# A change to a kernel

A Trainium2 kernel in raw Bass. Each change is traced through the code before it is run; then its result is given, and at the end why.

## The inputs

From the reference program:

~~~python
kernel_name = 'mk_sandwich_d1_jaxref_r4_d6cbc8'
~~~

The reference program's inputs, by name, type and shape:

~~~text
L0_attn_x: float32 [4, 1024, 256]
L0_attn_W_in: float32 [512, 256]
L0_attn_conv_w: float32 [256, 3]
L0_attn_W_x: float32 [96, 256]
L0_attn_W_dt: float32 [256, 64]
L0_attn_b_dt: float32 [256]
L0_attn_A_log: float32 [256, 16]
L0_attn_D_param: float32 [256]
L0_attn_W_C: float32 [256, 16]
L0_attn_W_out: float32 [256, 256]
L0_ffn_gate_w: float32 [8, 256]
L0_ffn_W1: float32 [8, 256, 1024]
L0_ffn_b1: float32 [8, 1024]
L0_ffn_W2: float32 [8, 1024, 256]
L0_ffn_b2: float32 [8, 256]
L0_ffn_sW1: float32 [256, 1024]
L0_ffn_sb1: float32 [1024]
L0_ffn_sW2: float32 [1024, 256]
L0_ffn_sb2: float32 [256]
~~~

## The kernel

This version passes the check below. Parts that the changes do not touch are left out, as marked.

~~~python
import itertools
from contextlib import ExitStack
import concourse.bass as bass
from concourse import mybir
T, D, F, E, NB, TB = 4096, 256, 1024, 8, 4, 1024
NC, TC = 8, 512
NTOK = T // 128
ROWS = 256
NTILE = (2 * T + E * (ROWS - 1)) // ROWS
NCOL = NTILE * ROWS // 128
CI, CT, CO, CM8, CTH, CTI, CMH, CEP, CP, CR, CV = 0, 128, 256, 384, 392, 408, 448, 456, 457, 458, 586
CW = 650
AHEAD = 4
NA, NS = 6, 6
FIRST_POST, LAST_POST, LAST_PREP = 2, 27, 29
FILL = 6
def timetable():
    rows, use, posted, direct = [], itertools.count(), set(), set()
    def say(*row):
        rows.append(row)
    def normalised(kind, i, split):
        say("stats", kind, i)
        yield
        yield
        say("normal", kind, i, split)
        yield
        yield
    def crossed(step, i):
        g0, g1 = next(use), next(use)
        say(step, i, 0, g0)
        yield
        say(step, i, 1, g1)
        say(step + "_out", i, 0, g0)
        yield
        say(step + "_out", i, 1, g1)
        yield
# ... lines 37 to 78 left out
        say("u", i)
        yield
    def main(i):
        say("spread", i, 0)
        for k in range(AHEAD):
            say("decay", i, k)
        for k in range(32):
            if k + AHEAD < 32:
                say("decay", i, k + AHEAD)
            if k % 2 == 0 and k < 30:
                say("spread", i, k // 2 + 1)
            say("scan", i, k)
            yield
    def post(i):
        c0, c1, w0, w1 = (next(use) for _ in range(4))
        say("cmat", i, 0, c0)
        yield
        say("ymul", i, 0, c0)
        say("cmat", i, 1, c1)
        yield
        say("ymul", i, 1, c1)
        say("yadd", i, 0)
        yield
        say("yadd", i, 1)
        say("wout", i, 0, w0)
        yield
        say("wout", i, 1, w1)
        say("gated", i, 0, w0)
        yield
        say("gated", i, 1, w1)
        late = i == NC - 1
        yield from normalised(2, i, late)
        say("residual", i, late)
        yield
        yield from normalised(3, i, late)
        say("store_xn", i)
        yield from crossed("nT", i)
        g = next(use)
        say("logit", i, g)
        yield
        say("lg_out", i, g)
        posted.add(i)
        yield
    def second(i, q):
        g = next(use)
        for part in range(4):
            say("s2", i, q, part, g)
            yield True
        say("s2_out", i, q, g)
        yield
# ... lines 129 to 151 left out
    def part(side, n):
        for _ in range(n):
            next(side, None)
    def length(gen):
        n = sum(1 for _ in gen)
        rows.clear()
        posted.clear()
        return n
# ... lines 160 to 224 left out
def emptied(step, a):
    i, n = (*a, 0, 0)[:2]
    if step in ("xT", "nT", "xc", "z"):
        return step + "_out", 2 * i + n + 1
    if step in ("dtc", "bp"):
        return step + "_out", i + 1
    if step == "dt":
        return "dt_out", 4 * i + 2 * n + 2
    if step == "cmat":
        return "ymul", 2 * i + n + 1
    if step == "wout":
        return "gated", 2 * i + n + 1
    if step == "logit":
        return "lg_out", i + 1
    if step == "s1":
        return "s1_out", 8 * (2 * i + n) + a[2] + 2
    if step == "s2" and a[2] == 3:
        return "s2_out", 2 * (2 * i + n) + 2
def banks():
    where, turns, before, held, last, at = {}, {}, {}, set(), {}, -1
    taking = {"xT", "nT", "xc", "z", "dtc", "bp", "dt", "cmat", "wout", "logit", "s1", "s2"}
    giving = {"xT_out", "nT_out", "xc_out", "z_out", "dtc_out", "bp_out", "dt_out", "ymul", "gated", "lg_out",
              "s1_out", "s2_out"}
    for step, *a in PLAN:
        if step in taking and a[-1] not in where:
            g = a[-1]
            assert len(held) < NGEN
            at = (at + 1) % NGEN
            while at in held:
                at = (at + 1) % NGEN
            held.add(at)
            where[g], before[g] = at, last.get(at)
            turns[g] = turns[before[g]] + 1 if before[g] is not None else 1
            last[at] = g
        elif step in giving:
            held.discard(where[a[3] if step == "s1_out" else a[-1]])
    return where, turns, before, [last[i] for i in range(NGEN)]
NGEN = 5
PLAN = timetable()
EMPTIED = {row[-1]: e for row in PLAN if (e := emptied(row[0], row[1:]))}
BANK, TURN, BEFORE, LAST = banks()
APART = sum(row[0] == "s_gelu" for row in PLAN)
RT_SUB, RT_BOTH, RT_EXPERT, RT_POS, RT_IDG, RT_END = 2, 17, 36, 48, 63, 67
def tiles(kind):
    return 8 if kind == 4 else 4
def act_tiles(kind, split):
    if not split:
        return range(tiles(kind))
    return (0, 1, 4, 5) if kind == 4 else (0, 2)
def dve_tiles(kind):
    return (2, 3, 6, 7) if kind == 4 else (1, 3)
def build(nc, x, W_inT, conv_w, W_xT, W_dtT, b_dt, A_log, D_param, W_CT, W_outT, gate_wT,
          W1, b1, W2, b2, sW1, sb1, sW2, sb2, cst, sel, out):
    f32, bf16, i32, u32 = mybir.dt.float32, mybir.dt.bfloat16, mybir.dt.int32, mybir.dt.uint32
    ALU, ACT, AX = mybir.AluOpType, mybir.ActivationFunctionType, mybir.AxisListType
    x1_d = nc.dram_tensor("x1_d", [T, D], f32, kind="Internal").ap()
    xn_d = nc.dram_tensor("xn_d", [T, D], f32, kind="Internal").ap()
    sh_d = nc.dram_tensor("sh_d", [T, D], f32, kind="Internal").ap()
    z_d = nc.dram_tensor("z_d", [2 * T, D], f32, kind="Internal").ap()
    with ExitStack() as ctx:
        at = [nc.sbuf_base + -nc.sbuf_base % 32]
        def put(name, shape, dt=f32):
            n = 2 if dt == bf16 else 4
            for s in shape[1:]:
                n *= s
            a = nc.alloc_sbuf_tensor_at(name, shape, dt, offset=at[0]).ap()
            at[0] += n + -n % 32
            return a
        def sem(name):
            return ctx.enter_context(nc.semaphore(name))
        def rows8(a):
            return a.rearrange("(j p) d -> p j d", p=128)
        C = put("C", [128, CW])
        SEL = put("SEL", [96, 16], bf16)
# ... lines 299 to 309 left out
        nea = put("nea", [128, 2, 16])
# ... lines 311 to 316 left out
        wts = put("wts", [128, 2, NTOK])
        texp = put("texp", [128, NTILE], i32)
        idg = put("idg", [128, NCOL], i32)
        ids = put("ids", [128, NCOL], i32)
        stats = {k: put(f"stats{k}", [128, 8, 6]) for k in (1, 2, 3, 4)}
        mv = {k: put(f"mv{k}", [128, 8, 2]) for k in (1, 2, 3, 4)}
        rs = {k: [put(f"rs{k}{i}", [128, 8]) for i in range(2)] for k in (1, 2, 3, 4)}
        nm = {k: [put(f"nm{k}{i}", [128, 8]) for i in range(2)] for k in (1, 2, 3, 4)}
        edge = put("edge", [128, 2, 8])
        carry = put("carry", [128, 32])
        start = at[0]
        nT = [put(f"nT{i}", [128, 2, 512]) for i in range(3)]
        hT = [put(f"hT{i}", [128, 8, 256]) for i in range(2)]
        O = [put(f"O{i}", [128, 2, 256]) for i in range(2)]
        kept = at[0]
        Xr = [put(f"Xr{i}", [128, 2, 256]) for i in range(2)]
        hx, hxT = put("hx", [128, 256]), put("hxT", [128, 2, 8])
        xnb = put("xnb", [128, 4, 256])
        xcp = put("xcp", [128, 2, 514])
        btmp = [put(f"btmp{i}", [96, 512]) for i in range(2)]
        xnT = put("xnT", [128, 2, 512])
        spt = put("spt", [128, 2, 512])
        xs = [put(f"xs{i}", [128, 2, 512]) for i in range(2)]
        dts = [put(f"dts{i}", [128, 2, 512]) for i in range(2)]
        us = [put(f"us{i}", [128, 2, 512]) for i in range(2)]
        zs = [put(f"zs{i}", [128, 4, 256]) for i in range(2)]
        dcb = [put(f"dcb{i}", [80, 512]) for i in range(2)]
        bst = [put(f"bst{i}", [96, 512], bf16) for i in range(2)]
        A = [put(f"A{i}", [128, 512]) for i in range(NA)]
        S0 = [[put(f"Ssum{i}{c}", [128, 512]) for c in range(2)] for i in range(2)]
        S = [put(f"S{i}", [128, 512]) for i in range(NS)]
        yb = put("yb", [128, 2, 512])
        gb = put("gb", [128, 4, 256])
        nb = put("nb", [128, 4, 256])
        top = at[0]
        at[0] = kept
        XS = [(put(f"XX{i}", [128, 8, 256]), put(f"SS{i}", [128, 8, 256])) for i in range(NB)]
        at[0] = kept
        OHp = put("OHp", [128, 64, 128])
        OHq = put("OHq", [128, 64, NCOL])
# ... lines 357 to 371 left out
        G = [put(f"G{i}", [128, 2, 256]) for i in range(3)]
# ... lines 373 to 375 left out
        late = at[0]
        at[0] = start
        DG = [put(f"DG{i}", [128, 128]) for i in range((kept - start) // 512)]
        at[0] = late
        DG += [put(f"DG{i}", [128, 128]) for i in range(len(DG), 2 * NTOK)]
        at[0] = routed
        Z = [[put(f"Z{n}{k}", [128, 2, 256]) for k in range(2)] for n in range(16)]
        PSUM = ctx.enter_context(nc.psum_tensor("psum", [128, 8 * 512], f32))
        PS = [PSUM[:, 512 * i:512 * i + 512] for i in range(8)]
        BB, UB = PS[0:2], PS[2]
        full = [sem(f"full{i}") for i in range(NGEN)]
        got_x = [sem(f"got_x{i}") for i in range(2)]
        got_hx, got_c, got_wx, got_v, got_s = sem("got_hx"), sem("got_c"), sem("got_wx"), sem("got_v"), sem("got_s")
        wx_zero, nea_exp, nea_neg = sem("wx_zero"), sem("nea_exp"), sem("nea_neg")
        edge_mv, edge_n, edge_t, edge_tc, edge_x, edge_done = (
            sem(n) for n in ("edge_mv", "edge_normal", "edge_turned", "edge_copied", "edge_xc", "edge_done"))
        statd = {k: sem(f"stats{k}_done") for k in (1, 2, 3, 4)}
        rstd = {k: sem(f"rstd{k}_done") for k in (1, 2, 3, 4)}
        nmd = {k: sem(f"nm{k}_done") for k in (1, 2, 3, 4)}
        norma = {k: sem(f"normal{k}_by_act") for k in (1, 2, 3, 4)}
        normv = {k: sem(f"normal{k}_by_dve") for k in (1, 2, 3, 4)}
        xT_out, xc_out, z_out = sem("xT_out"), sem("xc_out"), sem("z_out")
        halo, conv, xs_done, zs_done = sem("halo"), sem("conv"), sem("xs_done"), sem("zs_done")
        dtc_out, bp_out, split = sem("dtc_out"), sem("bp_out"), sem("split")
        dt_out, softp, dt_done = sem("dt_out"), sem("softplus"), sem("dt_done")
        u0, u1 = sem("u0"), sem("u1")
        spread, decay, mult, scan, nsum = sem("spread"), sem("decay"), sem("mult"), sem("scan"), sem("nsum")
        carried = sem("carried")
        ymul, yadd, gated = sem("ymul"), sem("yadd"), sem("gated")
        x1p, x1v = sem("x1_by_pool"), sem("x1_by_dve")
        got_xr = [sem(f"got_xr{i}") for i in range(2)]
        st_x1, st_xn = sem("stored_x1"), sem("stored_xn")
        nT_out, lg_out = sem("nT_out"), sem("lg_out")
        s1_out, s_gelu, s2_out = sem("s1_out"), sem("s_gelu"), sem("s2_out")
        st_sh = [sem(f"stored_sh{i}") for i in range(2)]
        rt, rt_exp, rt_rank, rt_tab = sem("route"), sem("route_exp"), sem("route_rank"), sem("route_table")
        got_w = [sem(f"got_w{i}") for i in range(2)]
# ... lines 413 to 418 left out
        got_l = [sem(f"got_l{i}") for i in range(NB)]
        got_z = [sem(f"got_z{i}") for i in range(16)]
        comb = sem("combined")
        resd = sem("result")
        st_out = [sem(f"stored_out{i}") for i in range(4)]
        emptying = {"xT_out": xT_out, "nT_out": nT_out, "xc_out": xc_out, "z_out": z_out, "dtc_out": dtc_out,
                    "bp_out": bp_out, "dt_out": dt_out, "ymul": ymul, "gated": gated, "lg_out": lg_out,
                    "s1_out": s1_out, "s2_out": s2_out}
        def bank(g):
            return PS[3 + BANK[g]]
        def xrows(i):
            return x[i // 2][TC * (i % 2):TC * (i % 2) + TC, :]
        def split_at(kind):
            return {1: 0, 2: NC - 1, 3: NC - 1, 4: NB - 1}[kind]
        def act_normals(kind, i):
            return tiles(kind) * (i + 1) - (tiles(kind) // 2 if i >= split_at(kind) else 0)
        block = ctx.enter_context(nc.Block())
        @block.tensor
        def _(eng):
            def take(g):
                if BEFORE[g] is not None:
                    name, value = EMPTIED[BEFORE[g]]
                    eng.wait_ge(emptying[name], value)
                return bank(g)
            for step, *a in PLAN:
                if step == "xT":
# ... lines 445 to 457 left out
                    for j in range(4):
                        t = eng.transpose(ps[:, 128 * j:128 * j + 128], xnb[:, j, 128 * c:128 * c + 128], ident)
                    t.then_inc(full[BANK[g]], 1)
                elif step == "xc":
                    i, c, g = a
# ... lines 463 to 471 left out
                    for k in range(2):
                        t = eng.matmul(ps, wxz[:, k, 128 * c:128 * c + 128], xnT[:, k, :], start=k == 0, stop=k == 1)
                    t.then_inc(full[BANK[g]], 1)
                elif step == "z":
                    i, q, g = a
                    ps = take(g)
                    for j in range(2):
                        for k in range(2):
                            t = eng.matmul(ps[:, 256 * j:256 * j + 256],
                                           xnT[:, k, 128 * (2 * q + j):128 * (2 * q + j) + 128],
                                           wxz[:, k, 256:512], start=k == 0, stop=k == 1)
                    t.then_inc(full[BANK[g]], 1)
                elif step == "dtc":
                    i, g = a
# ... lines 486 to 489 left out
                    for k in range(2):
                        t = eng.matmul(ps[0:80, :], wx[:, k, 0:80], xs[i % 2][:, k, :], start=k == 0, stop=k == 1)
                    t.then_inc(full[BANK[g]], 1)
                elif step == "bp":
                    i, g = a
                    ps = take(g)
                    for k in range(2):
                        t = eng.matmul(ps[0:96, :], wx[:, k, 80:176], xs[i % 2][:, k, :], start=k == 0, stop=k == 1)
                    t.then_inc(full[BANK[g]], 1)
                elif step == "dt":
                    i, c, g = a
# ... lines 501 to 505 left out
                    eng.matmul(ps, wdc[0:64, 128 * c:128 * c + 128], dcb[i % 2][0:64, :],
                               start=True, stop=True).then_inc(full[BANK[g]], 1)
                elif step == "spread":
                    i, n = a
                    m = 16 * i + n
                    if n == 0:
                        eng.wait_ge(split, 5 * i + 5)
                        if i == 0:
                            eng.wait_ge(edge_done, 1)
                    if m >= 2:
                        eng.wait_ge(scan, 2 * (m - 1))
                    eng.matmul(BB[m % 2], SEL[:, n:n + 1].to_broadcast([96, 128]), bst[i % 2],
                               start=True, stop=True).then_inc(spread, 1)
                elif step == "cmat":
                    i, c, g = a
                    ps = take(g)
                    eng.matmul(ps, wdc[64:80, 128 * c:128 * c + 128], dcb[i % 2][64:80, :],
                               start=True, stop=True).then_inc(full[BANK[g]], 1)
                elif step == "wout":
                    i, q, g = a
# ... lines 526 to 528 left out
                    for j in range(2):
                        for k in range(2):
                            t = eng.matmul(ps[:, 256 * j:256 * j + 256],
                                           yb[:, k, 128 * (2 * q + j):128 * (2 * q + j) + 128],
                                           wout[:, k, :], start=k == 0, stop=k == 1)
                    t.then_inc(full[BANK[g]], 1)
                elif step == "nT":
                    i, c, g = a
# ... lines 537 to 541 left out
                    for j in range(4):
                        t = eng.transpose(ps[:, 128 * j:128 * j + 128], nb[:, j, 128 * c:128 * c + 128], ident)
                    t.then_inc(full[BANK[g]], 1)
                elif step == "logit":
                    i, g = a
                    ps = take(g)
                    eng.wait_ge(nT_out, 2 * i + 2)
                    for j in range(4):
                        for k in range(2):
                            t = eng.matmul(ps[:, 8 * j:8 * j + 8], nT[i % 3][:, k, 128 * j:128 * j + 128],
                                           wg[:, k, :], start=k == 0, stop=k == 1)
                    t.then_inc(full[BANK[g]], 1)
                elif step == "s1":
                    i, q, f, g = a
# ... lines 556 to 558 left out
                    for ff in range(2):
                        for k in range(2):
                            t = eng.matmul(ps[:, 256 * ff:256 * ff + 256],
                                           s1[:, k, 128 * (f + ff):128 * (f + ff) + 128],
                                           nT[i % 3][:, k, 256 * q:256 * q + 256], start=k == 0, stop=k == 1)
                    t.then_inc(full[BANK[g]], 1)
                elif step == "s2":
                    i, q, part, g = a
# ... lines 567 to 577 left out
                    if part == 3:
                        t.then_inc(full[BANK[g]], 1)
                elif step == "count":
                    eng.wait_ge(rt, RT_BOTH)
# ... lines 582 to 661 left out
        def _(eng):
            def into(kind, b, j):
                return {1: xnb, 2: gb, 3: nb, 4: XS[b % NB][1]}[kind][:, j, :]
            def of(kind, b, j):
                if kind == 4:
                    return PS[4 * (b % 2) + j // 2][:, 256 * (j % 2):256 * (j % 2) + 256]
                return {1: xnb, 2: gb, 3: gb}[kind][:, j, :]
            def scales(kind, b):
                eng.wait_ge(rstd[kind], b + 1)
                if b >= 2:
                    eng.wait_ge(norma[kind], act_normals(kind, b - 2))
                n = tiles(kind)
                eng.scalar_tensor_tensor(nm[kind][b % 2][:, 0:n], mv[kind][:, 0:n, 0], -1.0, rs[kind][b % 2][:, 0:n],
                                         ALU.mult, ALU.mult).then_inc(nmd[kind], 1)
            def apply(kind, b):
                eng.wait_ge(nmd[kind], b + 1)
                for j in dve_tiles(kind):
                    eng.tensor_scalar(into(kind, b, j), of(kind, b, j), rs[kind][b % 2][:, j:j + 1],
                                      nm[kind][b % 2][:, j:j + 1], ALU.mult, ALU.add).then_inc(normv[kind], 1)
            done = [0]
            def one(i):
                i.then_inc(rt, 1)
                done[0] += 1
                eng.wait_ge(rt, done[0])
            def over_e(v):
                return v.unsqueeze(2).to_broadcast([128, NTOK, 8])
            def over_j(v):
                return v.unsqueeze(1).to_broadcast([128, NTOK, 8])
            def best(oh, m):
                one(eng.reduce_max(m, pr, axis=AX.X))
                one(eng.tensor_tensor(eq, pr, over_e(m), ALU.is_equal))
                one(eng.tensor_tensor(eq, eq, over_j(iom8), ALU.mult))
                one(eng.tensor_reduce(ix, eq, axis=AX.X, op=ALU.min))
                one(eng.tensor_tensor(oh, over_e(ix), over_j(iom8), ALU.is_equal))
            eng.wait_ge(got_c, 48)
            for step, *a in PLAN:
                if step == "stats":
                    kind, b = a
                    n = tiles(kind)
                    if kind == 1 and b == 0:
# ... lines 702 to 706 left out
                        eng.tensor_scalar(rs[4][0][0:8, 0:1], mv[4][0:8, 0, 1:2], eps[0:8], None,
                                          ALU.add).then_inc(edge_mv, 1)
                    for j in range(n):
                        if kind == 1 and j % 2 == 0:
# ... lines 711 to 729 left out
                    eng.tensor_scalar(rs[kind][b % 2][:, 0:n], mv[kind][:, 0:n, 1], eps, None,
                                      ALU.add).then_inc(statd[kind], 1)
                elif step == "normal":
                    kind, b, both = a
                    if kind == 1 and b == 0:
                        eng.wait_ge(edge_mv, 4)
                        eng.scalar_tensor_tensor(nm[4][0][0:8, 0:1], mv[4][0:8, 0, 0:1], -1.0, rs[4][0][0:8, 0:1],
                                                 ALU.mult, ALU.mult).then_inc(edge_mv, 1)
                        eng.wait_ge(edge_mv, 5)
                        eng.tensor_scalar(hx[0:8, :], hx[0:8, :], rs[4][0][0:8, 0:1], nm[4][0][0:8, 0:1],
                                          ALU.mult, ALU.add).then_inc(edge_n, 1)
                    if kind != 4 or b == NB - 1:
                        if kind != 4:
# ... lines 743 to 750 left out
                elif step == "conv":
# ... lines 752 to 758 left out
                    n = 6 * i + 3 * c
                    eng.tensor_scalar(p, xcp[:, c, 1:513], cw[:, c, 1:2], None, ALU.mult).then_inc(conv, 1)
                    eng.wait_ge(conv, n + 1)
                    eng.scalar_tensor_tensor(p, xcp[:, c, 0:512], cw[:, c, 0:1], p, ALU.mult, ALU.add).then_inc(conv, 1)
                    eng.wait_ge(conv, n + 2)
                    eng.scalar_tensor_tensor(p, xcp[:, c, 2:514], cw[:, c, 2:3], p, ALU.mult, ALU.add).then_inc(conv, 1)
                elif step == "split":
                    i, = a
                    n = 5 * i
                    to = bst[i % 2]
                    eng.wait_ge(bp_out, i + 1)
                    eng.tensor_copy(to[0:96, :], btmp[0]).then_inc(split, 1)
                    eng.wait_ge(split, n + 1)
                    eng.tensor_tensor(btmp[1], btmp[0], to[0:96, :], ALU.subtract).then_inc(split, 1)
                    eng.wait_ge(split, n + 2)
                    eng.tensor_copy(to[0:64, :], btmp[1][0:64, :]).then_inc(split, 1)
                    eng.wait_ge(split, n + 3)
                    eng.tensor_tensor(btmp[0][0:32, :], btmp[1][0:32, :], to[0:32, :], ALU.subtract).then_inc(split, 1)
                    eng.wait_ge(split, n + 4)
                    eng.tensor_copy(to[0:32, :], btmp[0][0:32, :]).then_inc(split, 1)
                elif step == "dt_sum":
                    i, = a
                    eng.wait_ge(softp, 2 * i + 2)
                    eng.scalar_tensor_tensor(dts[i % 2], spt, 1e-5, dts[i % 2], ALU.add, ALU.add).then_inc(dt_done, 1)
                elif step == "u":
                    i, = a
                    eng.wait_ge(dt_done, i + 1)
                    eng.wait_ge(xs_done, 2 * i + 2)
                    eng.tensor_tensor(us[i % 2][:, 0, :], dts[i % 2][:, 0, :], xs[i % 2][:, 0, :],
                                      ALU.mult).then_inc(u0, 1)
                elif step == "scan":
                    i, k = a
                    n, c, m = k // 2, k % 2, 32 * i + k
                    bb = BB[(m // 2) % 2]
                    if k == 0:
                        eng.wait_ge(u0, i + 1)
                    elif k == 1:
                        eng.wait_ge(u1, i + 1)
                    if c == 0:
                        eng.wait_ge(spread, m // 2 + 1)
                    bu = bb if c else UB
                    eng.tensor_tensor(bu, us[i % 2][:, c, :], bb, ALU.mult).then_inc(mult, 1)
                    eng.wait_ge(mult, m + 1)
                    eng.wait_ge(decay, m + 1)
                    if n:
                        s = 30 * i + k - 2
                        to = S[s % NS]
                        if s >= NS:
                            eng.wait_ge(nsum, s - NS + 1)
                    else:
                        to = S0[i % 2][c]
                    if i % 2:
                        if k == 0:
                            eng.wait_ge(carried, 32 * (i // 2 + 1))
                        first = carry[:, k:k + 1]
                    else:
                        first = 0.0
                    eng.tensor_tensor_scan(to, A[m % NA], bu, first, ALU.mult, ALU.add).then_inc(scan, 1)
                elif step == "ymul":
                    i, c, g = a
                    eng.wait_ge(nsum, 30 * i + 29 + c)
                    eng.wait_ge(full[BANK[g]], TURN[g])
                    eng.tensor_tensor(yb[:, c, :], S0[i % 2][c], bank(g), ALU.mult).then_inc(ymul, 1)
                elif step == "yadd":
                    i, c = a
                    eng.wait_ge(ymul, 2 * i + c + 1)
                    eng.scalar_tensor_tensor(yb[:, c, :], xs[i % 2][:, c, :], Dp[:, c:c + 1], yb[:, c, :],
                                             ALU.mult, ALU.add).then_inc(yadd, 1)
                elif step == "gated":
                    i, q, g = a
                    if q == 0:
                        eng.wait_ge(zs_done, i + 1)
                        if i:
                            eng.wait_ge(st_x1, 16 * i)
                            eng.wait_ge(norma[3], act_normals(3, i - 1))
                    eng.wait_ge(full[BANK[g]], TURN[g])
                    eng.tensor_tensor(gb[:, 2 * q:2 * q + 2, :], zs[i % 2][:, 2 * q:2 * q + 2, :],
                                      bank(g).rearrange("p (j d) -> p j d", j=2), ALU.mult).then_inc(gated, 1)
                elif step == "residual":
                    i, late = a
                    if late:
                        for q in range(2):
# ... lines 841 to 844 left out
                            eng.tensor_tensor(gb[:, 2 * q:2 * q + 2, :], Xr[r % 2], gb[:, 2 * q:2 * q + 2, :],
                                              ALU.add).then_inc(x1v, 1)
                elif step == "s2_out":
                    i, q, g = a
# ... lines 849 to 851 left out
                    if n >= 2:
                        eng.wait_ge(st_sh[n % 2], 16 * (n // 2))
                    eng.wait_ge(full[BANK[g]], TURN[g])
                    for j in range(2):
                        eng.tensor_tensor(O[n % 2][:, j, :], sb2t, bank(g)[:, 256 * j:256 * j + 256],
                                          ALU.add).then_inc(s2_out, 1)
                elif step == "top2":
                    eng.wait_ge(lg_out, NC)
# ... lines 860 to 922 left out
                elif step == "turn":
                    n, = a
                    eng.wait_ge(turned, n + 1)
                    if n >= 2:
                        m = 4 * (n - 2) + 3
                        eng.wait_ge(h_full[m % 3], m // 3 + 1)
                    eng.tensor_copy(xT[n % 2], PS[n % 2].rearrange("p (c t) -> p c t", c=2)).then_inc(xT_done, 1)
                elif step == "down":
                    n, = a
# ... lines 932 to 935 left out
                    for j in range(2):
                        eng.tensor_tensor(y[n % 3][:, j, :], bb2[n % 2], PS[6 + n % 2][:, 256 * j:256 * j + 256],
                                          ALU.add).then_inc(y_done, 1)
                elif step == "diagonal":
                    n, = a
# ... lines 941 to 943 left out
                    for m in range(2 * n, min(2 * n + 2, 2 * NTOK)):
                        eng.tensor_scalar(DG[m], ident, wts[:, m % 2, m // 2:m // 2 + 1], None,
                                          ALU.mult).then_inc(diag, 1)
                elif step == "result":
                    b, = a
                    XX, SS = XS[b]
                    for hh in range(4):
# ... lines 951 to 954 left out
                        else:
                            eng.wait_ge(norma[4], 8 * b + 2 * hh + 2)
                        eng.tensor_tensor(XX[:, sl, :], XX[:, sl, :], SS[:, sl, :], ALU.add).then_inc(resd, 1)
        @block.scalar
        def _(eng):
            def exp_ln():
                eng.preload_act_table_set("natural_log_exp_and_others")
            def evacuate(g):
                eng.wait_ge(full[BANK[g]], TURN[g])
                return bank(g)
            exp_ln()
            eng.wait_ge(got_v, 128)
            eng.activation(nea, nea, ACT.Exp).then_inc(nea_exp, 1)
            for step, *a in PLAN:
                if step == "normal":
# ... lines 970 to 975 left out
                    for j in act_tiles(kind, both):
                        of = (PS[4 * (b % 2) + j // 2][:, 256 * (j % 2):256 * (j % 2) + 256] if kind == 4
                              else {1: xnb, 2: gb, 3: gb}[kind][:, j, :])
                        eng.activation(to[:, j, :], of, ACT.Identity, bias=nm[kind][b % 2][:, j:j + 1],
                                       scale=rs[kind][b % 2][:, j:j + 1]).then_inc(norma[kind], 1)
                elif step == "xT_out":
                    i, c, g = a
                    if i == c == 0:
                        eng.wait_ge(edge_t, 1)
                        eng.copy(hxT, PS[0][:, 0:16].rearrange("p (c t) -> p c t", c=2)).then_inc(edge_tc, 1)
                    ps = evacuate(g)
                    if i and c == 0:
# ... lines 988 to 990 left out
                elif step == "xc_out":
                    i, c, g = a
                    if i == c == 0:
                        eng.wait_ge(edge_x, 1)
                        eng.copy(edge, PS[1][:, 0:16].rearrange("p (c t) -> p c t", c=2)).then_inc(edge_done, 1)
                    ps = evacuate(g)
                    if i and c == 0:
# ... lines 998 to 1013 left out
                elif step == "dtc_out":
                    i, g = a
                    ps = evacuate(g)
                    if i >= 2:
                        eng.wait_ge(ymul, 2 * (i - 1))
                    eng.copy(dcb[i % 2], ps[0:80, :]).then_inc(dtc_out, 1)
                elif step == "bp_out":
# ... lines 1021 to 1025 left out
                elif step == "dt_out":
                    i, c, g = a
                    ps = evacuate(g)
                    if c == 0:
# ... lines 1030 to 1032 left out
                        if i:
                            eng.wait_ge(dt_done, i)
                    eng.activation(dts[i % 2][:, c, :], ps, ACT.Relu, bias=bdt[:, c:c + 1]).then_inc(dt_out, 1)
                    eng.activation(spt[:, c, :], ps, ACT.Abs, bias=bdt[:, c:c + 1]).then_inc(dt_out, 1)
                elif step == "softplus":
                    i, = a
                    eng.wait_ge(dt_out, 4 * i + 4)
                    eng.activation(spt, spt, ACT.Exp, scale=-1.0).then_inc(softp, 1)
                    eng.wait_ge(softp, 2 * i + 1)
                    eng.activation(spt, spt, ACT.Ln, bias=1.0).then_inc(softp, 1)
                elif step == "decay":
                    i, k = a
                    m, n, c = 32 * i + k, k // 2, k % 2
                    if k == 0:
                        eng.wait_ge(dt_done, i + 1)
                        if i == 0:
                            eng.wait_ge(nea_neg, 1)
                    if m >= NA:
                        eng.wait_ge(scan, m - NA + 1)
                    eng.activation(A[m % NA], dts[i % 2][:, c, :], ACT.Exp, scale=nea[:, c, n:n + 1]).then_inc(decay, 1)
                elif step == "nT_out":
                    i, c, g = a
                    ps = evacuate(g)
                    if i >= 3 and c == 0:
                        eng.wait_ge(s1_out, 16 * (i - 2))
                        eng.wait_ge(lg_out, i - 2)
                    eng.copy(nT[i % 3][:, c, :], ps).then_inc(nT_out, 1)
                elif step == "lg_out":
                    i, g = a
# ... lines 1062 to 1081 left out
                elif step == "top2":
                    eng.wait_ge(rt, RT_SUB)
                    eng.activation(pr, pr, ACT.Exp).then_inc(rt_exp, 1)
                elif step == "up":
                    n, = a
# ... lines 1087 to 1089 left out
                    for f in range(0, 8, 2):
                        m = 4 * n + f // 2
                        eng.wait_ge(h_full[m % 3], m // 3 + 1)
                        for ff in range(2):
                            eng.activation(h[n % 2][:, f + ff, :], PS[3 + m % 3][:, 256 * ff:256 * ff + 256],
                                           ACT.Gelu, bias=bb1[n % 2][:, f + ff:f + ff + 1]).then_inc(h_done, 1)
        @block.gpsimd
        def _(eng):
            eng.memset(wx, 0.0).then_inc(wx_zero, 1)
            eng.wait_ge(got_c, 48)
            for step, *a in PLAN:
                if step == "stats":
                    kind, b = a
                    n = tiles(kind)
                    if kind == 1 and b == 0:
                        eng.wait_ge(edge_mv, 3)
                        eng.tensor_tensor(rs[4][0][0:8, 0:1], rs[4][0][0:8, 0:1], mhalf[0:8, 0:1],
                                          ALU.pow).then_inc(edge_mv, 1)
                    eng.wait_ge(statd[kind], 3 * b + 3)
                    eng.tensor_tensor(rs[kind][b % 2][:, 0:n], rs[kind][b % 2][:, 0:n], mhalf[:, 0:n],
                                      ALU.pow).then_inc(rstd[kind], 1)
                    if kind == 1 and b == 0:
                        eng.wait_ge(nea_exp, 1)
                        eng.tensor_scalar(nea, nea, -1.0, None, ALU.mult).then_inc(nea_neg, 1)
                elif step == "halo":
                    i, = a
# ... lines 1116 to 1120 left out
                    if i % 2:
                        eng.tensor_copy(xcp[:, :, 0:1], edge[:, :, 2 * s:2 * s + 1]).then_inc(halo, 1)
                        eng.memset(xcp[:, :, 513:514], 0.0).then_inc(halo, 1)
                    else:
                        eng.memset(xcp[:, :, 0:1], 0.0).then_inc(halo, 1)
                        eng.tensor_copy(xcp[:, :, 513:514], edge[:, :, 2 * s + 1:2 * s + 2]).then_inc(halo, 1)
                elif step == "u":
                    i, = a
                    eng.wait_ge(dt_done, i + 1)
                    eng.wait_ge(xs_done, 2 * i + 2)
                    if i >= 2:
                        eng.wait_ge(mult, 32 * (i - 1))
                    eng.tensor_tensor(us[i % 2][:, 1, :], dts[i % 2][:, 1, :], xs[i % 2][:, 1, :], ALU.mult).then_inc(u1, 1)
                elif step == "scan":
                    i, k = a
                    n, c = k // 2, k % 2
                    s = 30 * i + k - 2
                    eng.wait_ge(scan, 32 * i + k + 1)
                    of = S[s % NS] if n else S0[i % 2][c]
                    if i % 2 == 0:
                        eng.tensor_copy(carry[:, k:k + 1], of[:, 511:512]).then_inc(carried, 1)
                    if n:
                        to = S0[i % 2][c]
                        if i % 2 == 0:
                            eng.wait_ge(carried, 32 * (i // 2) + k - 1)
                        if n > 1:
                            eng.wait_ge(nsum, s - 1)
                        eng.tensor_tensor(to, to, of, ALU.add).then_inc(nsum, 1)
                elif step == "residual":
                    i, late = a
                    if not late:
                        for q in range(2):
                            r = 2 * i + q
                            eng.wait_ge(norma[2], 4 * i + 2 * q + 2)
                            eng.wait_ge(got_xr[r % 2], 16 * (r // 2 + 1))
                            eng.tensor_tensor(gb[:, 2 * q:2 * q + 2, :], Xr[r % 2], gb[:, 2 * q:2 * q + 2, :],
                                              ALU.add).then_inc(x1p, 1)
                elif step == "gather":
                    n, = a
# ... lines 1160 to 1177 left out
        def _(eng):
            def load_x(i):
                if i:
                    eng.wait_ge(xT_out, 2 * i)
                for q in range(2):
                    eng.dma_start(xnb[:, 2 * q:2 * q + 2, :], rows8(xrows(i))[:, 2 * q:2 * q + 2, :]).then_inc(got_x[q], 16)
# ... lines 1184 to 1191 left out
            for to, fr, n in [(0, 0, 64), (64, 80, 16)] + [(80 + 32 * g, 64, 16) for g in range(3)]:
                eng.dma_start(wx[:, :, to:to + n], wxv[:, :, fr:fr + n]).then_inc(got_wx, 16)
            eng.dma_start(wdc[0:64, :], W_dtT).then_inc(got_v, 16)
            eng.dma_start(wdc[64:80, :], W_CT).then_inc(got_v, 16)
            eng.dma_start(bdt, b_dt).then_inc(got_v, 16)
            eng.dma_start(nea, A_log.rearrange("(c p) n -> p c n", p=128)).then_inc(got_v, 16)
            eng.dma_start(SEL, sel).then_inc(got_v, 16)
            eng.dma_start(Dp, D_param).then_inc(got_v, 16)
# ... lines 1200 to 1203 left out
            eng.dma_start(sb1t, sb1).then_inc(got_s, 16)
            eng.dma_start(sb2t, sb2.unsqueeze(0).to_broadcast([128, D])).then_inc(got_s, 16)
            w1v = W1.rearrange("e (c p) f -> e p c f", p=128)
            w2v = W2.rearrange("e (c p) h -> e p c h", p=128)
            for step, *a in PLAN:
# ... lines 1209 to 1235 left out
                elif step == "weights":
# ... lines 1237 to 1244 left out
                    eng.dma_start(bb1[n % 2], b1[bass.ds(e, 1)].squeeze(0)).then_inc(got_w[n % 2], 16)
                    eng.dma_start(bb2[n % 2], b2[bass.ds(e, 1)].to_broadcast([128, D])).then_inc(got_w[n % 2], 16)
                elif step == "load_l":
                    b, = a
# ... lines 1249 to 1269 left out
def kernel(**inputs):
# ... lines 1271 to 1275 left out
    def a(name):
        return np.ascontiguousarray(inputs[name])
    def t(name):
        return np.ascontiguousarray(np.asarray(inputs[name]).T)
    def cols(name):
        return np.ascontiguousarray(np.asarray(inputs[name]).reshape(-1, 128).T)
# ... lines 1282 to 1296 left out
    A, Fp = "L0_attn_", "L0_ffn_"
# ... lines 1298 to 1309 left out
    aps = {n: nc.dram_tensor(n, v.shape, mb.dt.from_np(v.dtype), kind="ExternalInput").ap()
           for n, v in arrays.items()}
    out = nc.dram_tensor("out", (NB, TB, D), mb.dt.float32, kind="ExternalOutput").ap()
# ... lines 1313 to 1316 left out
~~~

## The check

Each version is built for the chip and then run in the instruction-level simulator with its race detector on. The run must end, and the outputs must be finite and agree with the reference within bounds. A version can fail by a data race, a semaphore race, a deadlock, NaN or inf, wrong values, a read of memory that it has not written, or a refusal by the build. The simulator fills memory that was never written with NaN and refuses most reads of bytes that still belong to an earlier tile.

## Change 1, to the kernel above

~~~diff
--- before.py
+++ after.py
@@ -10,8 +10,8 @@
 NCOL = NTILE * ROWS // 128
 CI, CT, CO, CM8, CTH, CTI, CMH, CEP, CP, CR, CV = 0, 128, 256, 384, 392, 408, 448, 456, 457, 458, 586
 CW = 650
-AHEAD = 4
-NA, NS = 6, 6
+AHEAD = 6
+NA, NS = 4, 4
 FIRST_POST, LAST_POST, LAST_PREP = 2, 27, 29
 FILL = 6
 def timetable():
@@ -85,9 +85,10 @@
         for k in range(32):
             if k + AHEAD < 32:
                 say("decay", i, k + AHEAD)
-            if k % 2 == 0 and k < 30:
-                say("spread", i, k // 2 + 1)
-            say("scan", i, k)
+            if k % 2 == 0:
+                if k < 30:
+                    say("spread", i, k // 2 + 1)
+                say("scan", i, k // 2)
             yield
     def post(i):
         c0, c1, w0, w1 = (next(use) for _ in range(4))
@@ -259,7 +260,7 @@
         elif step in giving:
             held.discard(where[a[3] if step == "s1_out" else a[-1]])
     return where, turns, before, [last[i] for i in range(NGEN)]
-NGEN = 5
+NGEN = 4
 PLAN = timetable()
 EMPTIED = {row[-1]: e for row in PLAN if (e := emptied(row[0], row[1:]))}
 BANK, TURN, BEFORE, LAST = banks()
@@ -323,7 +324,8 @@
         rs = {k: [put(f"rs{k}{i}", [128, 8]) for i in range(2)] for k in (1, 2, 3, 4)}
         nm = {k: [put(f"nm{k}{i}", [128, 8]) for i in range(2)] for k in (1, 2, 3, 4)}
         edge = put("edge", [128, 2, 8])
-        carry = put("carry", [128, 32])
+        carry = put("carry", [128, 2, 16])
+        a0 = [put(f"a0{i}", [128, 16]) for i in range(2)]
         start = at[0]
         nT = [put(f"nT{i}", [128, 2, 512]) for i in range(3)]
         hT = [put(f"hT{i}", [128, 8, 256]) for i in range(2)]
@@ -342,9 +344,9 @@
         zs = [put(f"zs{i}", [128, 4, 256]) for i in range(2)]
         dcb = [put(f"dcb{i}", [80, 512]) for i in range(2)]
         bst = [put(f"bst{i}", [96, 512], bf16) for i in range(2)]
-        A = [put(f"A{i}", [128, 512]) for i in range(NA)]
-        S0 = [[put(f"Ssum{i}{c}", [128, 512]) for c in range(2)] for i in range(2)]
-        S = [put(f"S{i}", [128, 512]) for i in range(NS)]
+        A = [put(f"A{i}", [128, 1024]) for i in range(NA)]
+        S0 = [put(f"Ssum{i}", [128, 1024]) for i in range(2)]
+        S = [put(f"S{i}", [128, 1024]) for i in range(NS)]
         yb = put("yb", [128, 2, 512])
         gb = put("gb", [128, 4, 256])
         nb = put("nb", [128, 4, 256])
@@ -382,7 +384,7 @@
         Z = [[put(f"Z{n}{k}", [128, 2, 256]) for k in range(2)] for n in range(16)]
         PSUM = ctx.enter_context(nc.psum_tensor("psum", [128, 8 * 512], f32))
         PS = [PSUM[:, 512 * i:512 * i + 512] for i in range(8)]
-        BB, UB = PS[0:2], PS[2]
+        BB, BU = PS[2:4], PSUM[:, 0:1024]
         full = [sem(f"full{i}") for i in range(NGEN)]
         got_x = [sem(f"got_x{i}") for i in range(2)]
         got_hx, got_c, got_wx, got_v, got_s = sem("got_hx"), sem("got_c"), sem("got_wx"), sem("got_v"), sem("got_s")
@@ -400,7 +402,7 @@
         dt_out, softp, dt_done = sem("dt_out"), sem("softplus"), sem("dt_done")
         u0, u1 = sem("u0"), sem("u1")
         spread, decay, mult, scan, nsum = sem("spread"), sem("decay"), sem("mult"), sem("scan"), sem("nsum")
-        carried = sem("carried")
+        carried, a_zero, a0_done, joined = sem("carried"), sem("a_zero"), sem("a0_done"), sem("joined")
         ymul, yadd, gated = sem("ymul"), sem("yadd"), sem("gated")
         x1p, x1v = sem("x1_by_pool"), sem("x1_by_dve")
         got_xr = [sem(f"got_xr{i}") for i in range(2)]
@@ -425,7 +427,7 @@
                     "bp_out": bp_out, "dt_out": dt_out, "ymul": ymul, "gated": gated, "lg_out": lg_out,
                     "s1_out": s1_out, "s2_out": s2_out}
         def bank(g):
-            return PS[3 + BANK[g]]
+            return PS[4 + BANK[g]]
         def xrows(i):
             return x[i // 2][TC * (i % 2):TC * (i % 2) + TC, :]
         def split_at(kind):
@@ -513,7 +515,7 @@
                         if i == 0:
                             eng.wait_ge(edge_done, 1)
                     if m >= 2:
-                        eng.wait_ge(scan, 2 * (m - 1))
+                        eng.wait_ge(mult, m - 1)
                     eng.matmul(BB[m % 2], SEL[:, n:n + 1].to_broadcast([96, 128]), bst[i % 2],
                                start=True, stop=True).then_inc(spread, 1)
                 elif step == "cmat":
@@ -787,38 +789,40 @@
                     eng.tensor_tensor(us[i % 2][:, 0, :], dts[i % 2][:, 0, :], xs[i % 2][:, 0, :],
                                       ALU.mult).then_inc(u0, 1)
                 elif step == "scan":
-                    i, k = a
-                    n, c, m = k // 2, k % 2, 32 * i + k
-                    bb = BB[(m // 2) % 2]
-                    if k == 0:
+                    i, n = a
+                    m, s = 16 * i + n, 15 * i + n - 1
+                    bb = BB[m % 2]
+                    if n == 0:
                         eng.wait_ge(u0, i + 1)
-                    elif k == 1:
                         eng.wait_ge(u1, i + 1)
-                    if c == 0:
-                        eng.wait_ge(spread, m // 2 + 1)
-                    bu = bb if c else UB
-                    eng.tensor_tensor(bu, us[i % 2][:, c, :], bb, ALU.mult).then_inc(mult, 1)
+                        if i == 0:
+                            eng.wait_ge(a_zero, NA)
+                        if i % 2:
+                            eng.wait_ge(a0_done, i + 1)
+                            eng.wait_ge(carried, 8 * (i + 1))
+                    eng.wait_ge(spread, m + 1)
+                    if m:
+                        eng.wait_ge(scan, m)
+                    eng.tensor_tensor(BU.rearrange("p (c t) -> p c t", c=2), us[i % 2], bb.unsqueeze(1).to_broadcast([128, 2, 512]), ALU.mult).then_inc(mult, 1)
                     eng.wait_ge(mult, m + 1)
-                    eng.wait_ge(decay, m + 1)
+                    if i % 2:
+                        eng.scalar_tensor_tensor(BU[:, 512:513], carry[:, 1, n:n + 1], a0[i % 2][:, n:n + 1], BU[:, 512:513],
+                                                 ALU.mult, ALU.add).then_inc(joined, 1)
+                        eng.wait_ge(joined, 16 * (i // 2) + n + 1)
+                    eng.wait_ge(decay, 2 * m + 2)
+                    to = S0[i % 2]
                     if n:
-                        s = 30 * i + k - 2
                         to = S[s % NS]
                         if s >= NS:
                             eng.wait_ge(nsum, s - NS + 1)
-                    else:
-                        to = S0[i % 2][c]
-                    if i % 2:
-                        if k == 0:
-                            eng.wait_ge(carried, 32 * (i // 2 + 1))
-                        first = carry[:, k:k + 1]
-                    else:
-                        first = 0.0
-                    eng.tensor_tensor_scan(to, A[m % NA], bu, first, ALU.mult, ALU.add).then_inc(scan, 1)
+                    eng.tensor_tensor_scan(to, A[m % NA], BU, carry[:, 0, n:n + 1] if i % 2 else 0.0,
+                                           ALU.mult, ALU.add).then_inc(scan, 1)
                 elif step == "ymul":
                     i, c, g = a
-                    eng.wait_ge(nsum, 30 * i + 29 + c)
+                    eng.wait_ge(nsum, 15 * i + 15)
                     eng.wait_ge(full[BANK[g]], TURN[g])
-                    eng.tensor_tensor(yb[:, c, :], S0[i % 2][c], bank(g), ALU.mult).then_inc(ymul, 1)
+                    eng.tensor_tensor(yb[:, c, :], S0[i % 2][:, 512 * c:512 * c + 512], bank(g),
+                                      ALU.mult).then_inc(ymul, 1)
                 elif step == "yadd":
                     i, c = a
                     eng.wait_ge(ymul, 2 * i + c + 1)
@@ -1042,14 +1046,18 @@
                     eng.activation(spt, spt, ACT.Ln, bias=1.0).then_inc(softp, 1)
                 elif step == "decay":
                     i, k = a
-                    m, n, c = 32 * i + k, k // 2, k % 2
+                    n, c, m = k // 2, k % 2, 16 * i + k // 2
                     if k == 0:
                         eng.wait_ge(dt_done, i + 1)
                         if i == 0:
                             eng.wait_ge(nea_neg, 1)
-                    if m >= NA:
+                        if i >= 2:
+                            eng.wait_ge(scan, 16 * (i - 1))
+                        eng.activation(a0[i % 2], nea[:, 1, :], ACT.Exp, scale=dts[i % 2][:, 1, 0:1]).then_inc(a0_done, 1)
+                    if m >= NA and c == 0:
                         eng.wait_ge(scan, m - NA + 1)
-                    eng.activation(A[m % NA], dts[i % 2][:, c, :], ACT.Exp, scale=nea[:, c, n:n + 1]).then_inc(decay, 1)
+                    eng.activation(A[m % NA][:, 513 * c:512 + 512 * c], dts[i % 2][:, c, c:512], ACT.Exp,
+                                   scale=nea[:, c, n:n + 1]).then_inc(decay, 1)
                 elif step == "nT_out":
                     i, c, g = a
                     ps = evacuate(g)
@@ -1096,6 +1104,8 @@
         @block.gpsimd
         def _(eng):
             eng.memset(wx, 0.0).then_inc(wx_zero, 1)
+            for k in range(NA):
+                eng.memset(A[k][:, 512:513], 0.0).then_inc(a_zero, 1)
             eng.wait_ge(got_c, 48)
             for step, *a in PLAN:
                 if step == "stats":
@@ -1129,22 +1139,19 @@
                     eng.wait_ge(dt_done, i + 1)
                     eng.wait_ge(xs_done, 2 * i + 2)
                     if i >= 2:
-                        eng.wait_ge(mult, 32 * (i - 1))
+                        eng.wait_ge(mult, 16 * (i - 1))
                     eng.tensor_tensor(us[i % 2][:, 1, :], dts[i % 2][:, 1, :], xs[i % 2][:, 1, :], ALU.mult).then_inc(u1, 1)
                 elif step == "scan":
-                    i, k = a
-                    n, c = k // 2, k % 2
-                    s = 30 * i + k - 2
-                    eng.wait_ge(scan, 32 * i + k + 1)
-                    of = S[s % NS] if n else S0[i % 2][c]
+                    i, n = a
+                    s = 15 * i + n - 1
+                    to, of = S0[i % 2], S[s % NS] if n else S0[i % 2]
+                    eng.wait_ge(scan, 16 * i + n + 1)
                     if i % 2 == 0:
-                        eng.tensor_copy(carry[:, k:k + 1], of[:, 511:512]).then_inc(carried, 1)
+                        eng.tensor_copy(carry[:, :, n:n + 1], of.rearrange("p (c t) -> p c t", c=2)[:, :, 511:512]).then_inc(carried, 1)
+                        eng.wait_ge(carried, 8 * i + n + 1)
                     if n:
-                        to = S0[i % 2][c]
-                        if i % 2 == 0:
-                            eng.wait_ge(carried, 32 * (i // 2) + k - 1)
                         if n > 1:
-                            eng.wait_ge(nsum, s - 1)
+                            eng.wait_ge(nsum, s)
                         eng.tensor_tensor(to, to, of, ALU.add).then_inc(nsum, 1)
                 elif step == "residual":
                     i, late = a
~~~

### Trace

1. Hunks in order.
- AHEAD 6; NA = NS = 4.
- `main` emits one "scan" row per even k, with index n = k // 2.
- NGEN 4, which touches `full`, BANK, TURN, LAST and the `held` assertion.
- `carry` becomes [128, 2, 16]; `a0` is two [128, 16] tiles.
- A, S0 and S become [128, 1024].
- BB moves to banks 2 and 3, BU takes banks 0 and 1, and `bank(g)` starts at bank 4.
- Semaphores a_zero, a0_done and joined are new.
- Spread waits on `mult` instead of `scan`.
- DVE scan covers both channel halves; the ymul wait and operand change.
- ACT decay fills two parts of one A slot and first computes a0.
- GpSimd zeroes column 512 of A, and its u wait, carry copy and sums are recounted.

2. Space. The known tiles grow by 4096 (A), 0 (S0), 4096 (S) and 128 (a0) bytes per partition. From `start`, nT, hT and O take 32768, and Xr through nb take 117856, for 150624 bytes. The visible constants and expected weights before `start` are some tens of KiB, against about 208 KiB usable, so the limit is not near. `(kept - start) // 512` is still 64, so DG keeps its 64 tiles.

3. A slots. For c = 0 the output is `A[..][:, 0:512]` from dts columns 0:512. For c = 1 it is 513:1024 (511 columns) from dts columns 1:512. Is column 512 ever unwritten? GpSimd memsets it in all four slots, and DVE waits `a_zero` >= 4 before the first scan. No decay touches it later. Every scanned column has a writer.

4. Decay order. Decay of pair m waits `scan >= m - 3` when m >= 4. At k = 0 of chunk 0, rows for pairs 0, 1 and 2 are already issued and pair 3 starts, with no wait. At k = 2 pair 4 waits scan >= 1, and scan 0 is earlier in PLAN. Last in the chunk: k = 24 and 25 emit decay 30 and 31 (pair 15), waiting scan >= 12; scans 0 to 11 precede. The c = 1 half has no wait but follows c = 0 on ACT's strict FIFO. DVE waits `decay >= 2*m + 2`, both halves. At chunk 1, pair 16 waits scan >= 13, also earlier. No cycle appears despite AHEAD 6 with four slots, since six halves are three slots.

5. a0. It is exp(nea[:,1,n] * dts[:,1,0]), the decay of the skipped first element of half 1. For i = 0 `nea_neg` precedes it. For i = 2 it waits scan >= 16, covering all chunk 0 work; for i = 3 scan >= 32 covers the joined reads of chunk 1. DVE waits `a0_done >= i + 1` in odd chunks. Both operands are SBUF, and the scale is [128, 1]. Covered.

6. Recurrence value. At column 512 the scan gives 0 * state + BU[512], so half 0 does not leak. In odd chunks BU[512] first gains carry[:,1,n] * a0[n], and half 0 starts at carry[:,0,n]. Even chunks start at zero in both halves, matching two chunks per batch row. The arithmetic is that of two separate scans.

7. DVE waits around BU. The multiply waits spread >= m + 1 and scan >= m, then mult >= m + 1 before BU is read. `joined >= 16*(i//2) + n + 1` is 1..16 for i = 1 and 17..32 for i = 3, agreeing with 16 increments per odd chunk. Same-engine read-after-write needs a semaphore by the Trainium skill (VectorE: DVE Perf Modes), and each such pair has one.

8. Operand legality. The multiply has one SBUF input and one PSUM input; the joined operation has SBUF carry and a0 plus PSUM BU; the scan has SBUF A plus PSUM BU. The rule of one PSUM tensor input, stated under the Trainium skill's PSUM page, is kept. BU is fp32 over two adjacent banks, and the engine notes allow a multi-bank PSUM read; the one-bank limit is stated for matmul outputs. The shape [128, 2, 512] matches on all three operands.

9. Banks. Do the edge results in PS[0] and PS[1] collide with BU? Spread 0 waits edge_done, which follows ACT's copy from PS[1], and DVE's first BU write waits spread >= 1. ACT's PS[0] copy is earlier in FIFO order. Closed by those two waits. Spread m waits mult >= m - 1, so the reader of BB[m % 2] at m - 2 is complete. For m = 2 that is mult >= 1; for the last, m = 127, mult >= 126. Generic groups use banks 4 to 7, apart from these.

10. Four generic banks. `assert len(held) < NGEN` needs at most three held at a take. `crossed` and wout hold one between yields and two momentarily, and s2 holds one over four parts. Three such sides peak at four in use. The prep and shared rows are partly left out, so overlap inside them cannot be counted. Late uses of PS[3] and LAST are also left out.

11. Carry. GpSimd waits scan >= 16i + n + 1, then copies columns 511 and 1023 into `carry[:, :, n:n+1]`, both [128, 2, 1]. It waits carried >= 8i + n + 1: 1..16 for i = 0, 17..32 for i = 2. Chunk 1 on DVE needs 16 and chunk 3 needs 32, both exact. Chunk 2's first overwrite waits scan >= 33, so chunk 1's reads are over.

12. Sums. Before the add at n there are 15i + n - 1 = s adds, and the wait is nsum >= s for n > 1. Slot reuse waits nsum >= s - 3: at s = 4 that is 1, freeing slot 0; at the last, s = 119, it is 116, freeing slot 115 % 4 = 3. In even chunks the carry copy is waited before the nsum increment, so the copy also ends before reuse. For n = 1 the copy from S0 is followed by its carried wait before S0 is modified.

13. Chunk boundaries. ymul waits nsum >= 15i + 15, all 15 adds; its 512c slice matches the half. S0[i % 2] is rewritten two chunks later, after ymul in DVE order, with yadd waiting on it. GpSimd's us wait of mult >= 16(i - 1) equals all multiplies through chunk i - 2. DVE's half of us is rewritten after that chunk's mult waits. bst is rewritten by DVE after it has waited for all 16 spreads of chunk i - 2.

14. Weighing. All visible counts, shapes and orders agree. The riskiest new access is BU's write over banks 0 and 1, closed by `eng.wait_ge(scan, m)` for reuse and by edge_done through spread for the first write. The remaining doubt is the unseen scheduling and late-phase rows with NGEN = 4. The forecast is a pass.

Verdict before the run: it passes the check (chance of passing: 81 in 100).

### Result

The version passed the check. It also gave the right result on a Trainium2 chip.

## Why change 1 passed

A near version failed with a data race:

~~~text
RaceCondition: Single-core race (core 0)
WRITE(psum) without proper synchronization with prior op READ(psum) which is DVE instruction #43, but this WRITE is only synchronized with DVE instructions through #42.
Prior Instruction I-3967 : DVE TensorScalarPtr wait:S[decay]>=4 out=[dt.float32@S0_132_set:[[1024, 128], [1, 1024]]] in=[dt.float32@A1_127_set:[[1024, 128], [1, 1024]], 0, dt.float32@psum_set:[[4096, 128], [1, 1024]]] op0=AluOpType.mult reverse0=False op1=AluOpType.add reverse1=False apply_transpose=False is_tensor_scalar_addr=False is_scalar_tensor_tensor=True is_tensor_tensor_scan=True negate_second_output=False  update:S[scan]++1
[cut]
~~~

From that version to this one:

~~~diff
--- before.py
+++ after.py
@@ -516,5 +516,5 @@
                             eng.wait_ge(edge_done, 1)
                     if m >= 2:
-                        eng.wait_ge(scan, m - 1)
+                        eng.wait_ge(mult, m - 1)
                     eng.matmul(BB[m % 2], SEL[:, n:n + 1].to_broadcast([96, 128]), bst[i % 2],
                                start=True, stop=True).then_inc(spread, 1)
@@ -802,4 +802,6 @@
                             eng.wait_ge(carried, 8 * (i + 1))
                     eng.wait_ge(spread, m + 1)
+                    if m:
+                        eng.wait_ge(scan, m)
                     eng.tensor_tensor(BU.rearrange("p (c t) -> p c t", c=2), us[i % 2], bb.unsqueeze(1).to_broadcast([128, 2, 512]), ALU.mult).then_inc(mult, 1)
                     eng.wait_ge(mult, m + 1)
~~~

`BU` is one buffer over banks 0 and 1, and every pair reuses it. Multiply m overwrites what scan m-1 reads, with only DVE queue order between them unless a wait intervenes.

The near version had no such wait. Its matmul waited `eng.wait_ge(scan, m - 1)`, so `spread >= m + 1` showed DVE only that scans through m-2 were complete. The reported read waits `S[decay]>=4` and uses `A1`, so 2m + 2 = 4 and m = 1. The cut message does not name the writer; it is likely the multiply of m = 2. There the old matmul wait is scan >= 1, which covers scan 0 only. "only synchronized with DVE instructions through #42" fits: scan 1 is #43, one past.

`if m: eng.wait_ge(scan, m)` gives scan >= 2 there and covers it. The matmul may then wait on `mult`, since only the multiply reads `BB`: mult >= m - 1 covers the reader of m-2.

In the old kernel, the c = 1 multiply and its `mult` wait came between successive uses of `UB`, proving the earlier c = 0 scan complete.

The deciding rule, that this same-engine overwrite needs a completion wait, comes from the message. The Trainium skill's VectorE page measures the read-after-write case, not this order.

The trace in hindsight. The forecast was right. Steps 7 and 14 decided it: they name `eng.wait_ge(scan, m)` as the guard on reuse of `BU`. Step 9 correctly recounts mult >= 1 at m = 2 and mult >= 126 at m = 127. Step 2 rested on an estimate of "some tens of KiB" before `start`, and step 10 left the bank overlap uncounted because scheduling rows are omitted; the pass settles that this build fits and that `assert len(held) < NGEN` holds. Step 8 cited a multi-bank read for an operand that is also written across two banks; the simulator and chip runs accepted that write.

To carry over. When separate scratch buffers or half-width operations are merged into one buffer reused each trip, check that the next write waits for the last reader's own completion. A wait reached through another engine may prove only an older trip complete.
